# A change to a kernel

A Trainium2 kernel in raw Bass. Each change is traced through the code before it is run; then its result is given, and at the end why.

## The inputs

From the reference program:

~~~python
kernel_name = 'mk_perceiver_d1_seqx_r2_9a9e29'
~~~

The reference program's inputs, by name, type and shape:

~~~text
x: float32 [16, 64, 512]
ctx_1024: float32 [16, 1601, 512]
L0_xattn_Wq: float32 [512, 512]
L0_xattn_bq: float32 [512]
L0_xattn_Wk: float32 [512, 512]
L0_xattn_bk: float32 [512]
L0_xattn_Wv: float32 [512, 512]
L0_xattn_bv: float32 [512]
L0_attn_c_attn_w: float32 [1536, 512]
L0_attn_c_attn_b: float32 [1536]
L0_attn_q2l_w: float32 [32, 32]
L0_attn_q2l_b: float32 [32]
L0_attn_kv2l_w: float32 [32, 32]
L0_attn_kv2l_b: float32 [32]
L0_attn_l2o_w: float32 [32, 32]
L0_attn_l2o_b: float32 [32]
L0_attn_wqk_w: float32 [32, 32]
L0_attn_wqk_b: float32 [32]
L0_attn_cproj_w: float32 [512, 512]
L0_attn_cproj_b: float32 [512]
L0_ffn_W1: float32 [2048, 512]
L0_ffn_b1: float32 [2048]
L0_ffn_W2: float32 [512, 2048]
L0_ffn_b2: float32 [512]
~~~

## The kernel

This version passes the check below. Parts that the changes do not touch are left out, as marked.

~~~python
from collections import namedtuple
from contextlib import ExitStack
import numpy as np
from concourse import mybir
ALU = mybir.AluOpType
ACT = mybir.ActivationFunctionType
F32 = mybir.dt.float32
BF16 = mybir.dt.bfloat16
F8 = mybir.dt.float8e4
AX_X = mybir.AxisListType.X
P = 128
B, T, D = 16, 64, 512
S = 1601
PAIR = 2
NP = B // PAIR
KC = D // P
H, HD = 16, 32
GH = P // HD
F = 4 * D
FT = S // P
REM = S - FT * P
NT = FT + 1
GT = 2
NG = FT // GT + 1
LOADS = [(0, 4), (4, 8), (8, 12), (12, 13)]
SCALAR_GROUPS = (0, 2, 3, 4, 5, 6)
XSCALE = float(D) ** -0.5
ASCALE = float(HD) ** -0.5
EPS = 1e-5
QB = 127.0
ROUND = 12582912.0
NEG = -1e30
FfnBuffers = namedtuple("FfnBuffers", "hidden hq hq_t xq xq_t")
def group_tiles(g):
    return list(range(GT * g, min(GT * g + GT, NT)))
def group_cols(g):
    return GT * P if g < NG - 1 else REM
def rows_of(t):
    return P if t < FT else REM
def build(nc, x, ctx, xWq, xbq, xWk, xbk, xWv, xbv, caw, cab, q2lw, q2lb, kv2lw, kv2lb,
          l2ow, l2ob, wqkw, wqkb, cpw, cpb, W1, b1, W2, b2, ident_in, rope_in, mask_in, out):
# ... lines 42 to 45 left out
    with ExitStack() as stack:
        def sb(name, shape, dt=F32):
            return stack.enter_context(nc.sbuf_tensor(name, shape, dt))
        signals = {}
        def sem(name):
            if name not in signals:
                signals[name] = stack.enter_context(nc.semaphore(name))
            return signals[name]
        def nth(pair, per, k):
            return pair * per + (k + 1)
        ctx_nat = sb("ctx_nat", [P, PAIR, NT, D])
        ctx_t = sb("ctx_t", [P, PAIR * 2 * KC * GT * P])
# ... lines 58 to 81 left out
        blat_row = sb("blat_row", [P, 3 * D])
        bv_row = sb("bv_row", [P, D])
        bout_row = sb("bout_row", [P, D])
        b2_row = sb("b2_row", [P, D])
        kb_row = sb("kb_row", [P, D])
        mask = sb("mask", [P, T])
        ident = sb("ident", [P, P])
        ident_b = sb("ident_b", [P, P], BF16)
        rope = sb("rope", [P, 2, HD])
        small = sb("small", [P, 128])
        psum = stack.enter_context(nc.psum_tensor("psum", [P, 8, 512], F32))
        banks = [psum[:, n, :] for n in range(8)]
        tr_banks, s_banks, d_banks = banks[0:4], banks[4:6], banks[6:8]
        v_bank = tr_banks[3]
        def ctx_t_of(b, g):
            w = KC * GT * P
            at = (b * 2 + g % 2) * w
            return ctx_t[:, at:at + w].rearrange("p (k s) -> p k s", k=KC)
        p_t = ctx_t[:, 0:NT * P].rearrange("p (j q) -> p j q", j=NT)
        y_n = scores[:, 0:D]
        y_t = xn_t
        q_lat, k_lat, rope_tmp = arena_a[:, 0:D], arena_a[:, D:2 * D], arena_a[:, 2 * D:4 * D]
        att = arena_a[:, 0:H * T].rearrange("p (h k) -> p h k", h=H)
        att_two = arena_a[:, 0:H * T].rearrange("p (m k) -> p m k", k=2 * T)
        k_bd = arena_b[:, :].rearrange("p (c g k) -> p c g k", c=KC, g=GH)
        att_t = arena_b[:, 0:H // 2 * P].rearrange("p (m q) -> p m q", m=H // 2)
        q_rt = x1n_t
        def ffn_buffers(c):
            free = ctx_nat[:, :, :, :].rearrange("p b j d -> p (b j d)")
            first, second = (arena_a, arena_b) if c else (free[:, 0:F], free[:, F:2 * F])
            bf = second[:, 0:F].bitcast(BF16)
            return FfnBuffers(hidden=first[:, 0:F], hq=bf[:, 0:F], hq_t=bf[:, F:2 * F].rearrange("p (k q) -> p k q", q=P),
                              xq=bf[:, F:F + D], xq_t=bf[:, F + D:F + 2 * D].rearrange("p (k q) -> p k q", k=KC))
        ya_t = qf_t
        def flat_(t):
            return t[:, :, :].rearrange("p k n -> p (k n)")
        def col(n, w=1):
            return small[:, n:n + w]
        ln_cols = {1: 0, 2: 16, 3: 32}
        c_dot, m_grp, m_row, m_neg, e_bias, e_sum, e_rec = 48, 49, 56, 57, 58, 59, 60
        h_max, h_am, h_rec, h_rs, h_sc, x_am, x_rec, x_rs, x_sc = 61, 65, 66, 67, 68, 69, 70, 71, 72
        a_neg, a_sum = 73, 89
        q_bias, bqbk, half, wqkb_col, w1s, w2s = 105, 109, 110, 111, 112, 113
        t1, t1n, t2, t2n = 114, 115, 116, 117
        slots = [ctx_nat[:, :, :, :].rearrange("p b j d -> p (b j d)")[:, n * 2048:(n + 1) * 2048] for n in range(6)]
        slots += [ctx_t[:, n * 2048:(n + 1) * 2048] for n in range(2)]
        slots = [s.rearrange("p (k n) -> p k n", k=KC) for s in slots]
        bd_nat = arena_a[:, 0:4 * P].rearrange("p (m n) -> p m n", m=4)
        bd_t = arena_a[:, 4 * P:6 * P].rearrange("p (m n) -> p m n", m=2)
        bk_wide = arena_a[:, 6 * P:10 * P].rearrange("p (k n) -> p k n", k=KC)
        l2ob_wide = arena_a[:, 10 * P:11 * P]
        cab_wide = scores[:, 0:3 * KC * P].rearrange("p (k n) -> p k n", k=3 * KC)
        ones = x2n[:, P:2 * P]
        cols_in = x2n[:, 0:32]
        lat_rows = x2n[:, 32:96]
        cpb_row = y_out
        cp_t = arena_b[:, :].rearrange("p (k n) -> p k n", k=KC)
        abs_sum = x2n[:, 2 * P:2 * P + 16]
        abs_tot = x2n[:, 2 * P + 16:2 * P + 18]
        wsc = x2n[:, 2 * P + 18:2 * P + 22]
        abs_junk = x1n[:, :].bitcast(BF16)
        stages = [arena_a, arena_b]
        neg_part = [x2[:, :].bitcast(BF16), y_out[:, :].bitcast(BF16)]
        tern = [v_bd[:, 0, :, :, :].rearrange("p m e l -> p (m e l)").bitcast(BF16), flat_(qf_t).bitcast(BF16), flat_(x1n_t).bitcast(BF16), x1n[:, :].bitcast(BF16)]
        WQ, WK, WV, CP, CA = 0, 1, 2, 3, 4
        slot_of = [6, 7, 0, 3, 4, 2, 5] + [1, 6, 7, 1, 6, 7, 1, 6]
        blocks = [xWq, xWk, xWv, cpw] + [caw[r * D:(r + 1) * D, :] for r in range(3)]
        blocks += [W1[n * D:(n + 1) * D, :] for n in range(4)]
        blocks += [W2[:, n * D:(n + 1) * D] for n in range(4)]
        FFN0 = 7
        made = [("fold", m) for m in range(KC)] + [("kb", 0), ("cols", 0)]
        made += [("wv", k) for k in range(KC)] + [("cp", k) for k in range(KC)] + [("bd", 0)]
        made += [("lat", n) for n in range(3 * KC)] + [("blat", r) for r in range(3)]
        made += [("wout", c) for c in range(KC)] + [("bout", 0)]
        PIECES = 16
        def evac_engine(u):
            return {"bd": 0, "cols": 1, "kb": 0, "blat": 1, "bout": 1}.get(made[u][0], u % 2)
        def made_count(name, n):
            u = made.index((name, n))
            return sum(evac_engine(v) == evac_engine(u) for v in range(u + 1))
        pro_full = [sem("pro_full_act"), sem("pro_full_dve")]
        pro_free = [sem("pro_free_act"), sem("pro_free_dve")]
        totals = [sum(evac_engine(u) == e for u in range(len(made))) for e in (0, 1)]
        def wait_made(eng, name, n):
            u = made.index((name, n))
            eng.wait_ge(pro_free[evac_engine(u)], made_count(name, n))
        tail_uses = ["f_xqt"] + [f"f_h{n}" for n in range(4)] + ["a_xt", "f_hqt0", "f_hqt1", "f_o",
                     "a_q", "a_k", "a_qt", "a_kt", "a_qf"] + [f"a_s{n}" for n in range(2)] + [
                     f"a_pt{n}" for n in range(2)] + ["a_y", "a_o"]
        last_uses = ["a_xt", "a_q", "a_k", "f_xqt"] + [f"f_h{n}" for n in range(4)] + [
            "a_qt", "a_kt", "a_qf", "a_s0", "a_s1", "f_hqt0", "f_hqt1", "f_o", "a_pt0", "a_pt1", "a_y", "a_o"]
        def tail_bank(name):
            return d_banks[tail_uses.index(name) % 2]
        def flat(t):
            return t[:, :, :].rearrange("p k n -> p (k n)")
        def made_dst(kind, n):
            if kind == "fold":
                return wqk_fold[:, n, :]
            if kind == "kb":
                return kb_row[:, :]
            if kind == "wv":
                return wv_t[:, n, :]
            if kind == "cp":
                return cp_t[:, n, :]
            if kind == "lat":
                return wlat_t[:, n % KC, (n // KC) * D:(n // KC + 1) * D]
            if kind == "wout":
                return wout_t[:, n, :]
            raise AssertionError(kind)
        def tern_dst(n):
            blk, part = divmod(n, 2)
            if blk < 4:
                at = blk * D + part * D // 2
                return w1_t[:, :, at:at + D // 2]
            return w2_t[:, (blk - 4) * 4:(blk - 3) * 4, part * D // 2:(part + 1) * D // 2]
        def tern_bank(n):
            return d_banks[n % 2].bitcast(BF16).rearrange("p (m n) -> p m n", m=KC)
        def copy_group(eng, b, g):
            w = len(group_tiles(g))
            r = rows_of(group_tiles(g)[-1])
            at = psum[:, 2 * b:2 * b + w, :].rearrange("p t (k s) -> p k t s", k=KC)[:, :, :, 0:r]
            to = ctx_t_of(b, g)[:, :, :].rearrange("p k (t s) -> p k t s", s=P)[:, :, 0:w, 0:r]
            if w == 1:
                at, to = at[:, :, 0, :], to[:, :, 0, :]
            return eng.activation(to, at, ACT.Copy) if eng is nc.scalar else eng.tensor_copy(to, at)
        def copy_keys(eng, g):
            r = slice(g * HD, (g + 1) * HD)
            to, at = k_bd[r, :, g, :], tail_bank("a_kt")[r, :].rearrange("p (k q) -> p k q", k=KC)
            return eng.activation(to, at, ACT.Copy) if eng is nc.scalar else eng.tensor_copy(to, at)
        def copy_probs(eng, n):
            t0, t1_ = 4 * n, min(4 * n + 4, NT)
            r = rows_of(t1_ - 1)
            to = p_t[0:r, t0:t1_, :].rearrange("p j q -> p (j q)")
            at = tr_banks[n][0:r, 0:(t1_ - t0) * P]
            return eng.activation(to, at, ACT.Copy) if eng is nc.scalar else eng.tensor_copy(to, at)
        block = stack.enter_context(nc.Block())
        @block.sync
        def _(sp):
            def load_block(n):
                sp.dma_start(slots[slot_of[n]], blocks[n].rearrange("(k p) n -> p k n", p=P)).then_inc(sem(f"slot_in{slot_of[n]}"), 16)
            def load_ctx_of(i, q, b):
                t0, t1_ = LOADS[q]
                if q < len(LOADS) - 1:
                    sp.dma_start(ctx_nat[:, b, t0:t1_, :], ctx_full[i, b, :, t0:t1_, :]).then_inc(sem(f"ctx_in{q}"), 16)
                else:
                    sp.dma_start(ctx_nat[0:REM, b, t0, :], ctx_rest[i, b]).then_inc(sem(f"ctx_in{q}"), 16)
            def load_ctx(i, q):
                for b in range(PAIR):
                    load_ctx_of(i, q, b)
            for k in range(KC):
                for n in (WQ, WK):
                    sp.dma_start(slots[slot_of[n]][:, k, :], blocks[n][k * P:(k + 1) * P, :]).then_inc(sem(f"fold_in{k}"), 16)
            sp.dma_start(x_in[:, :], x_pairs[0]).then_inc(sem("x_in"), 16)
            for n in range(WV, FFN0 + 1):
                load_block(n)
            wait_made(sp, "fold", KC - 1)
            wait_made(sp, "kb", 0)
            load_block(FFN0 + 1)
            wait_made(sp, "cols", 0)
            load_block(FFN0 + 2)
            wait_made(sp, "wv", KC - 1)
            wait_made(sp, "wv", KC - 2)
            load_ctx_of(0, 0, 0)
            for n in range(3, 8):
                sp.wait_ge(sem("abs_sum"), 2 * (n - 2))
                load_block(FFN0 + n)
                if n == 4:
                    wait_made(sp, "lat", KC - 1)
                    wait_made(sp, "lat", KC - 2)
                    load_ctx_of(0, 0, 1)
            wait_made(sp, "lat", 3 * KC - 1)
            wait_made(sp, "lat", 3 * KC - 2)
            load_ctx_of(0, 1, 1)
            sp.wait_ge(sem("abs_sum"), 14)
            load_ctx_of(0, 1, 0)
            wait_made(sp, "bout", 0)
            wait_made(sp, "wout", KC - 1)
            wait_made(sp, "wout", KC - 2)
            sp.sem_inc(sem("stored"), 16)
            def load_x(i):
                sp.wait_ge(sem("c_xn"), i + 1)
                sp.wait_ge(sem("c_xb"), i + 1)
                sp.dma_start(x_in[:, :], x_pairs[i + 1]).then_inc(sem("x_in"), 16)
            for n in range(8):
                if n == 2:
                    load_ctx(0, 2)
                    load_ctx(0, 3)
                    load_x(0)
                if n >= 2:
                    sp.wait_ge(sem("tern_made"), 2 * (n - 1))
                sp.dma_start(stages[n % 2][:, :].rearrange("p (k n) -> p k n", k=KC),
                             blocks[FFN0 + n].rearrange("(k p) n -> p k n", p=P)).then_inc(sem(f"stage_in{n % 2}"), 16)
            def body(i, c, a, f):
                if c is True:
                    load_x(i)
                if f:
                    sp.wait_ge(sem("f_o_free"), i - 1)
                    sp.dma_start(out_pairs[i - 2], y_out[:, :]).then_inc(sem("stored"), 16)
                if c and c != "last":
                    for q in range(len(LOADS)):
                        sp.wait_ge(sem(f"c_pv{q}"), i + 1)
                        load_ctx(i + 1, q)
            body(0, "first", False, False)
            body(1, True, True, False)
            with sp.Fori(2, NP - 1) as i:
                body(i, True, True, True)
            body(NP - 1, "last", True, True)
            body(NP, False, True, True)
            body(NP + 1, False, False, True)
            sp.wait_ge(sem("stored"), 16 * (NP + 1))
        @block.gpsimd
        def _(pool):
            nc.gpsimd.memset(arena_a[:, 0:4 * P], 0.0).then_inc(sem("bd_zero"), 1)
            nc.gpsimd.memset(ones, 1.0).then_inc(sem("ones"), 1)
            nc.gpsimd.memset(col(half), -0.5).then_inc(sem("half"), 1)
            pool.wait_ge(sem("bd_zero"), 1)
            for m, w in enumerate((q2lw, kv2lw, wqkw, l2ow)):
                for g in range(GH):
                    pool.dma_start(bd_nat[g * HD:(g + 1) * HD, m, g * HD:(g + 1) * HD], w).then_inc(sem("bd_in"), 16)
            pool.wait_ge(sem("half"), 1)
            def rsqrt(n, value):
                pool.wait_ge(sem(f"ln{n}_var"), value)
                nc.gpsimd.tensor_tensor(col(ln_cols[n] + 9), col(ln_cols[n] + 8), col(half), ALU.pow).then_inc(sem(f"ln{n}_rstd"), 1)
            rsqrt(1, 1)
            def body(i, c, a, f):
                if a and not f and c:
                    pool.wait_ge(sem("tern_turned"), PIECES)
                    nc.gpsimd.memset(v_bd[:, :, :, :, :], 0.0).then_inc(sem("v_zero"), 1)
                if a and not c:
                    rsqrt(2, i)
                    pool.wait_ge(sem("a_y"), i - 1)
                    nc.gpsimd.memset(arena_b[:, :], 0.0).then_inc(sem("a_zero"), 1)
                    pool.wait_ge(sem("c_x1n"), i)
                    nc.gpsimd.tensor_tensor(x1[:, :], x1[:, :], bout_row[:, :], ALU.add).then_inc(sem("c_x1b"), 1)
                    rsqrt(3, i - 1)
                    pool.wait_ge(sem("a_x2n"), i - 1)
                    nc.gpsimd.tensor_tensor(x2[:, :], x2[:, :], b2_row[:, :], ALU.add).then_inc(sem("a_x2b"), 1)
                    return
                if f:
                    rsqrt(3, i - 1)
                if a:
                    rsqrt(2, i)
                if f:
                    pool.wait_ge(sem("a_x2n"), i - 1)
                    nc.gpsimd.tensor_tensor(x2[:, :], x2[:, :], b2_row[:, :], ALU.add).then_inc(sem("a_x2b"), 1)
                if a:
                    pool.wait_ge(sem("c_x1n"), i)
                    nc.gpsimd.tensor_tensor(x1[:, :], x1[:, :], bout_row[:, :], ALU.add).then_inc(sem("c_x1b"), 1)
                if c:
                    if c != "first":
                        pool.wait_ge(sem("c_x1"), i)
                    else:
                        pool.wait_ge(sem("rows_in"), 16 * 8)
                    pool.wait_ge(sem("c_xn"), i + 1)
                    nc.gpsimd.tensor_tensor(xb[:, :], x_in[:, :], bv_row[:, :], ALU.add).then_inc(sem("c_xb"), 1)
                    if c != "last":
                        rsqrt(1, i + 2)
                if a:
                    if f:
                        pool.wait_ge(sem("f_o"), i - 1)
                    else:
                        pool.wait_ge(sem("tern_made"), PIECES)
                    pool.sem_inc(sem("pool_passed"), 1)
                    nc.gpsimd.memset(arena_b[:, :], 0.0).then_inc(sem("a_zero"), 1)
            body(0, "first", False, False)
            body(1, True, True, False)
            with pool.Fori(2, NP - 1) as i:
# ... lines 349 to 353 left out
        def _(pe):
            def transposes(bank, src, width):
                for n in range(width // P):
                    mm = nc.tensor.transpose(bank[:, n * P:(n + 1) * P], src(n), ident[:, :])
                return mm
            def product(bank, lhs, rhs, k=KC):
                for n in range(k):
                    mm = nc.tensor.matmul(bank, lhs(n), rhs(n), start=(n == 0), stop=(n == k - 1))
                return mm
            def staged(n):
                return slots[slot_of[n]]
            def loaded(n):
                pe.wait_ge(sem(f"slot_in{slot_of[n]}"), 16)
            for u, (kind, n) in enumerate(made):
                bank = banks[u % 8]
# ... lines 369 to 390 left out
                elif kind in ("wv", "cp"):
                    if kind == "wv" and n == 0:
                        pe.wait_ge(sem("ident_in"), 16)
                        pe.wait_ge(sem("ident_b"), 1)
                    s = WV if kind == "wv" else CP
                    loaded(s)
                    mm = transposes(bank, lambda v: staged(s)[:, v, n * P:(n + 1) * P], D)
                elif kind == "lat":
                    r, m = divmod(n, KC)
                    loaded(CA + r)
# ... lines 401 to 404 left out
                elif kind == "blat":
                    pe.wait_ge(sem("wide"), 1)
                    for c in range(KC):
                        mm = nc.tensor.matmul(bank[:, c * P:(c + 1) * P], cab_wide[:, n * KC + c, :],
                                              bd_t[:, min(n, 1), :], start=True, stop=True)
                elif kind == "wout":
                    wait_made(pe, "cp", KC - 1)
                    wait_made(pe, "cp", KC - 2)
                    mm = nc.tensor.matmul(bank[:, :], bd_nat[:, 3, :], cp_t[:, n, :], start=True, stop=True)
                elif kind == "bout":
                    mm = product(bank[:, :], lambda k: l2ob_wide, lambda k: cp_t[:, k, :])
                mm.then_inc(pro_full[evac_engine(u)], 1)
            for e in (0, 1):
                pe.wait_ge(pro_free[e], totals[e])
            def body(i, c, a, f):
                def claim(name):
                    n = tail_uses.index(name)
                    order = last_uses if a and not c else tail_uses
                    before = [u for u in order[:order.index(name)]
                              if tail_uses.index(u) % 2 == n % 2 and (a if u[0] == "a" else f)]
                    if before:
                        last = before[-1]
# ... lines 427 to 431 left out
                        elif last[:3] == "a_s":
                            pe.wait_ge(sem("a_s_free"), nth(i - 1, 2, int(last[3])))
                        else:
                            pe.wait_ge(sem(last + "_free"), i - 1 if last[0] == "f" else i)
                    return tail_bank(name)
                def tern_turn(count=1):
                    for _ in range(count if c == "first" else 0):
                        n = next(pieces)
                        pe.wait_ge(sem("tern_made"), n + 1)
# ... lines 441 to 448 left out
                def ctx_transposes(g):
                    if not c:
                        return
                    for b in range(PAIR):
                        if g > 0:
                            pe.wait_ge(sem(f"c_ctxt_{b}"), nth(i, NG, g - 1))
                        for t in group_tiles(g):
                            if b == 0:
                                for q, (t0, _) in enumerate(LOADS):
                                    if t == t0:
                                        pe.wait_ge(sem(f"ctx_in{q}"), (i + 1) * 32)
                            r = rows_of(t)
                            bank = tr_banks[2 * b + t % GT]
                            for k in range(KC):
                                mm = nc.tensor.transpose(bank[:, k * P:k * P + r], ctx_nat[0:r, b, t, k * P:(k + 1) * P],
                                                         ident[0:r, 0:r])
                        mm.then_inc(sem(f"c_tr_{b}"), 1)
# ... lines 466 to 480 left out
                def c_xnt():
                    pe.wait_ge(sem("c_xn"), i + 1)
                    if c != "first":
                        pe.wait_ge(sem("c_x1"), i)
                    transposes(s_banks[1], lambda k: xn[:, k * P:(k + 1) * P], D).then_inc(sem("c_xt"), 1)
                def c_query():
                    pe.wait_ge(sem("c_xt_free"), i + 1)
                    for m in range(KC):
                        mm = product(s_banks[0][:, m * P:(m + 1) * P], lambda k: wqk_fold[:, k, m * P:(m + 1) * P],
                                     lambda k: xn_t[:, k, :])
                    mm.then_inc(sem("c_q"), 1)
# ... lines 492 to 512 left out
                def c_yt():
                    pe.wait_ge(sem("c_yn"), i + 1)
                    transposes(tr_banks[0], lambda k: y_n[:, k * P:(k + 1) * P], D).then_inc(sem("c_yt"), 1)
                def c_wv():
                    pe.wait_ge(sem("c_yt_free"), i + 1)
                    product(s_banks[1][:, :], lambda k: y_t[:, k, :], lambda k: wv_t[:, k, :]).then_inc(sem("c_o"), 1)
                def f_xqt():
                    bank = claim("f_xqt")[:, :].bitcast(BF16)
                    pe.wait_ge(sem("a_xq"), i - 1)
                    for k in range(KC):
                        mm = nc.tensor.transpose(bank[:, k * P:(k + 1) * P], buf.xq[:, k * P:(k + 1) * P], ident_b[:, :])
                    mm.then_inc(sem("f_xqt"), 1)
                def f_hidden():
                    pe.wait_ge(sem("f_xqt_free"), i - 1)
                    for n in range(4):
                        bank = claim(f"f_h{n}")
                        pe.sem_inc(sem("pe_passed"), 1)
                        product(bank[:, :], lambda k: buf.xq_t[:, k, :],
                                lambda k: w1_t[:, k, n * D:(n + 1) * D]).then_inc(sem("f_h"), 1)
                def f_hqt():
                    pe.wait_ge(sem("f_hq"), i - 1)
                    for n in range(2):
                        bank = claim(f"f_hqt{n}")[:, :].bitcast(BF16)
                        for k in range(8):
                            at = (8 * n + k) * P
                            mm = nc.tensor.transpose(bank[:, k * P:(k + 1) * P], buf.hq[:, at:at + P], ident_b[:, :])
                        mm.then_inc(sem(f"f_hqt{n}"), 1)
                def f_o():
                    bank = claim("f_o")
                    for n in range(2):
                        pe.wait_ge(sem(f"f_hqt{n}_free"), i - 1)
                    pe.sem_inc(sem("pe_passed"), 1)
                    product(bank[:, :], lambda k: buf.hq_t[:, k, :], lambda k: w2_t[:, k, :], F // P).then_inc(sem("f_o"), 1)
                def a_xt():
                    bank = claim("a_xt")
                    pe.wait_ge(sem("c_x1n"), i)
                    transposes(bank, lambda k: x1n[:, k * P:(k + 1) * P], D).then_inc(sem("a_xt"), 1)
                def a_lat(name, r):
                    bank = claim(name)
                    pe.wait_ge(sem("a_xt_free"), i)
                    product(bank[:, :], lambda k: x1n_t[:, k, :],
                            lambda k: wlat_t[:, k, r * D:(r + 1) * D]).then_inc(sem(name), 1)
# ... lines 555 to 565 left out
                def a_turn(name, src):
                    bank = claim(name)
                    pe.wait_ge(sem("a_rope"), i)
                    transposes(bank, lambda k: src[:, k * P:(k + 1) * P], D).then_inc(sem(name), 1)
                def a_qf():
                    bank = claim("a_qf")
                    pe.wait_ge(sem("a_qt_free"), i)
                    for k in range(KC):
                        mm = nc.tensor.matmul(bank[:, k * P:(k + 1) * P], wqk_bd[:, :], q_rt[:, k, :], start=True, stop=True)
                    mm.then_inc(sem("a_qf"), 1)
                def a_scores():
                    pe.wait_ge(sem("a_qf_free"), i)
                    for n in range(2):
                        pe.wait_ge(sem(f"a_kt{n}_free"), i)
                    w = GH * T
                    for n in range(KC):
                        if n % 2 == 0:
                            bank = claim(f"a_s{n // 2}")
                        for b in range(PAIR):
                            at = bank[b * T:(b + 1) * T, n % 2 * w:(n % 2 + 1) * w].rearrange("p (g k) -> p g k", g=GH)
                            mm = nc.tensor.matmul(at, qf_t[:, n, b * T:(b + 1) * T], k_bd[:, n, :, b * T:(b + 1) * T],
                                                  start=True, stop=True)
                        if n % 2:
                            mm.then_inc(sem("a_s"), 1)
                def a_probs():
                    pe.wait_ge(sem("a_norm"), i)
                    for n in range(2):
                        bank = claim(f"a_pt{n}")
                        transposes(bank, lambda k: att_two[:, 4 * n + k, :], D).then_inc(sem(f"a_pt{n}"), 1)
                def a_y():
                    bank = claim("a_y")
                    for n in range(2):
                        pe.wait_ge(sem(f"a_pt{n}_free"), i)
                    for k in range(KC):
                        for b in range(PAIR):
                            for e in range(2):
                                two = 2 * k + e
                                at = k * P + b * T
                                mm = nc.tensor.matmul(bank[e * T:(e + 1) * T, at:at + T],
                                                      v_bd[:, b, two, :, :].rearrange("p e l -> p (e l)"),
                                                      att_t[:, two, b * T:(b + 1) * T], start=True, stop=True)
                    mm.then_inc(sem("a_y"), 1)
                def a_o():
                    bank = claim("a_o")
                    pe.wait_ge(sem("a_y_free"), i)
                    product(bank[:, :], lambda k: ya_t[:, k, :], lambda k: wout_t[:, k, :]).then_inc(sem("a_o"), 1)
                pieces = iter(range(PIECES))
                buf = ffn_buffers(c)
                if not c and a:
                    a_xt()
                    a_lat("a_q", 0)
                    a_lat("a_k", 1)
                    f_xqt()
                    a_values()
                    f_hidden()
                    a_turn("a_qt", q_lat)
                    a_turn("a_kt", k_lat)
                    a_qf()
                    a_scores()
                    f_hqt()
                    f_o()
                    a_probs()
                    a_y()
                    a_o()
                    return
                ctx_transposes(0)
                if c:
                    c_xnt()
                ctx_transposes(1)
                if c == "first":
                    pe.wait_ge(sem("abs_sum"), PIECES)
                    pe.wait_ge(sem("ones"), 1)
                    nc.tensor.matmul(d_banks[0][:, 0:PIECES], ones, abs_sum, start=True, stop=True).then_inc(sem("w_sum"), 1)
                if c:
                    c_query()
                ctx_transposes(2)
                if f:
                    f_xqt()
                ctx_scores(0)
                tern_turn()
                if f:
                    f_hidden()
                ctx_scores(1)
                tern_turn()
                ctx_transposes(3)
                ctx_scores(2)
                tern_turn(2)
                ctx_transposes(4)
                if a:
                    a_xt()
                ctx_scores(3)
                tern_turn(2)
                if f:
                    f_hqt()
                ctx_transposes(5)
                tern_turn(2)
                if f:
                    f_o()
                if a:
                    a_lat("a_q", 0)
                    a_lat("a_k", 1)
                ctx_scores(4)
                tern_turn()
                ctx_transposes(6)
                ctx_scores(5)
                tern_turn()
                ctx_scores(6)
                tern_turn(2)
                if a:
                    a_values()
                    a_turn("a_qt", q_lat)
                    a_turn("a_kt", k_lat)
                if c:
                    c_probs()
                if a:
                    a_qf()
                    a_scores()
                if c:
                    c_values()
                tern_turn(2)
                if a:
                    a_probs()
                if c:
                    c_yt()
                tern_turn(2)
                if a:
                    a_y()
                if c:
                    c_wv()
                if a:
                    a_o()
            body(0, "first", False, False)
            pe.wait_ge(sem("tern_out"), PIECES)
            body(1, True, True, False)
            with pe.Fori(2, NP - 1) as i:
                body(i, True, True, True)
            body(NP - 1, "last", True, True)
            body(NP, False, True, True)
            body(NP + 1, False, False, True)
        @block.scalar
        def _(act):
            def load(dst, src, signal):
                act.dma_start(dst, src).then_inc(sem(signal), 16)
            def row(src, parts=P):
                return src.rearrange("(a n) -> a n", a=1).to_broadcast([parts, src.shape[0]])
            with nc.allow_non_contiguous_dma(reason="bias vectors as columns"):
                load(cols_in[:, 0:4], xbq.rearrange("(k p) -> p k", p=P), "bqk_in")
                load(cols_in[:, 4:8], xbk.rearrange("(k p) -> p k", p=P), "bqk_in")
                load(ident[:, :], ident_in, "ident_in")
                load(rope[:, :, :], rope_in, "consts_in")
                load(mask[:, :], mask_in, "consts_in")
                load(cols_in[:, 8:20], cab.rearrange("(k p) -> p k", p=P), "cols_in")
                for g in range(GH):
                    load(cols_in[g * HD:(g + 1) * HD, 20:21], l2ob.rearrange("(p a) -> p a", a=1), "cols_in")
                    load(small[g * HD:(g + 1) * HD, wqkb_col:wqkb_col + 1], wqkb.rearrange("(p a) -> p a", a=1), "cols_in")
            load(lat_rows[:, 0:HD], row(q2lb), "rows_in")
            load(lat_rows[:, HD:2 * HD], row(kv2lb), "rows_in")
            load(bv_row[:, :], row(xbv), "rows_in")
            load(cpb_row[:, :], row(cpb), "rows_in")
            load(b2_row[:, :], row(b2), "rows_in")
            for n in range(3):
                load(b1_row[:, n * 768:min(F, (n + 1) * 768)], row(b1[n * 768:min(F, (n + 1) * 768)]), "rows_in")
            def abs_block(n):
                slot = slot_of[FFN0 + n]
                act.wait_ge(sem(f"slot_in{slot}"), 16 * slot_of[WV:FFN0 + n + 1].count(slot))
                for m in (2 * n, 2 * n + 1):
                    if m:
                        act.wait_ge(sem("abs_sum"), m)
                    at = slots[slot][:, :, :].rearrange("p k n -> p (k n)")[:, m % 2 * 1024:(m % 2 + 1) * 1024]
                    nc.scalar.activation(abs_junk, at, ACT.Abs, accum_out=abs_sum[:, m:m + 1]).then_inc(sem("abs_sum"), 1)
            abs_at = {("lat", 0): 0, ("lat", 3): 1, ("lat", 6): 2, ("lat", 9): 3, ("wout", 0): 4, ("wout", 1): 5,
                      ("wout", 2): 6, ("bout", 0): 7}
            for u, (kind, n) in enumerate(made):
                if (kind, n) in abs_at:
                    abs_block(abs_at[kind, n])
                if evac_engine(u):
                    continue
                bank = banks[u % 8]
                act.wait_ge(pro_full[0], made_count(kind, n))
                if kind == "bd":
                    nc.scalar.activation(bd_t[:, :, :].rearrange("p m n -> p (m n)"), bank[:, 0:2 * P], ACT.Copy)
                    done = nc.scalar.activation(wqk_bd[:, :], bank[:, 2 * P:3 * P], ACT.Copy)
                else:
                    done = nc.scalar.activation(made_dst(kind, n), bank[:, :], ACT.Copy)
                done.then_inc(pro_free[0], 1)
            def body(i, c, a, f):
                def ctx_out(g):
                    if not c:
                        return
                    if g >= 2:
                        act.wait_ge(sem("c_s"), nth(i, NG, g - 2))
                    for b in range(PAIR):
                        if b == 0 or g in SCALAR_GROUPS:
                            act.wait_ge(sem(f"c_tr_{b}"), nth(i, NG, g))
                            copy_group(nc.scalar, b, g).then_inc(sem(f"c_ctxt_{b}"), 1)
                def tern_out(count):
                    for _ in range(count if c == "first" else 0):
                        n = next(pieces)
                        act.wait_ge(sem("tern_turned"), n + 1)
                        nc.scalar.activation(tern_dst(n), tern_bank(n), ACT.Copy, saturate=False).then_inc(sem("tern_out"), 1)
                def hidden_gelu():
                    for n in range(4):
                        act.wait_ge(sem("f_h_free"), nth(i - 2, 4, n))
                        part = buf.hidden[:, n * D:(n + 1) * D]
                        nc.scalar.activation(part, part, ACT.Gelu).then_inc(sem("f_gelu"), 1)
                def hq_out():
                    act.wait_ge(sem("f_hqt0"), i - 1)
                    nc.scalar.activation(buf.hq_t[:, 0:8, :].rearrange("p k q -> p (k q)"), tail_bank("f_hqt0")[:, :].bitcast(BF16),
                                         ACT.Copy).then_inc(sem("f_hqt0_free"), 1)
                def xt_out():
                    act.wait_ge(sem("a_xt"), i)
                    nc.scalar.activation(flat(x1n_t), tail_bank("a_xt")[:, :], ACT.Copy).then_inc(sem("a_xt_free"), 1)
                def query_key_out():
                    act.wait_ge(sem("a_qt"), i)
                    nc.scalar.activation(flat(q_rt), tail_bank("a_qt")[:, :], ACT.Copy).then_inc(sem("a_qt_free"), 1)
                    act.wait_ge(sem("a_kt"), i)
                    act.wait_ge(sem("a_zero"), i)
                    for g in range(2):
                        done = copy_keys(nc.scalar, g)
                    done.then_inc(sem("a_kt0_free"), 1)
                def qf_out():
                    act.wait_ge(sem("a_qf"), i)
                    nc.scalar.activation(flat(qf_t), tail_bank("a_qf")[:, :], ACT.Identity,
                                         bias=col(wqkb_col)).then_inc(sem("a_qf_free"), 1)
                def att_exp():
                    act.wait_ge(sem("a_max"), i)
                    for h in range(H):
                        done = nc.scalar.activation(att[:, h, :], att[:, h, :], ACT.Exp, bias=col(a_neg + h),
                                                    accum_out=col(a_sum + h))
                    done.then_inc(sem("a_exp"), 1)
                def att_out():
                    act.wait_ge(sem("a_pt0"), i)
                    nc.scalar.activation(att_t[:, 0:4, :].rearrange("p m q -> p (m q)"), tail_bank("a_pt0")[:, :],
                                         ACT.Copy).then_inc(sem("a_pt0_free"), 1)
                def y_out_of_psum():
                    act.wait_ge(sem("a_y"), i)
                    nc.scalar.activation(flat(ya_t), tail_bank("a_y")[:, :], ACT.Copy).then_inc(sem("a_y_free"), 1)
                pieces = iter(range(PIECES))
                buf = ffn_buffers(c)
                if not c and a:
                    xt_out()
                    query_key_out()
                    qf_out()
                    hidden_gelu()
                    att_exp()
                    hq_out()
                    att_out()
                    y_out_of_psum()
                    return
                ctx_out(0)
                if c:
                    act.wait_ge(sem("c_xt"), i + 1)
                    nc.scalar.activation(flat(xn_t), s_banks[1][:, :], ACT.Copy).then_inc(sem("c_xt_free"), 1)
                ctx_out(1)
                ctx_out(2)
                tern_out(2)
                if f:
                    hidden_gelu()
                ctx_out(3)
                tern_out(2)
                ctx_out(4)
                tern_out(2)
                if a:
                    xt_out()
                if f:
                    hq_out()
                ctx_out(5)
                tern_out(3)
                ctx_out(6)
                tern_out(1)
                if c:
                    act.wait_ge(sem("c_bias"), i + 1)
                    nc.scalar.activation(scores[:, :], scores[:, :], ACT.Exp, bias=col(e_bias), scale=XSCALE,
                                         accum_out=col(e_sum)).then_inc(sem("c_exp"), 1)
                tern_out(2)
                if a:
                    query_key_out()
                if c:
                    act.wait_ge(sem("c_pt0"), i + 1)
                    copy_probs(nc.scalar, 0).then_inc(sem("c_pt0_free"), 1)
                if a:
                    qf_out()
                if c:
                    act.wait_ge(sem("c_pt2"), i + 1)
                    copy_probs(nc.scalar, 2).then_inc(sem("c_pt2_free"), 1)
                tern_out(2)
                if a:
                    att_exp()
                    att_out()
                if c:
                    act.wait_ge(sem("c_yt"), i + 1)
                    nc.scalar.activation(flat(y_t), tr_banks[0][:, :], ACT.Copy).then_inc(sem("c_yt_free"), 1)
                tern_out(2)
                if a:
                    y_out_of_psum()
            body(0, "first", False, False)
            body(1, True, True, False)
            with act.Fori(2, NP - 1) as i:
                body(i, True, True, True)
            body(NP - 1, "last", True, True)
            body(NP, False, True, True)
            body(NP + 1, False, False, True)
        @block.vector
        def _(dve):
            vec = nc.vector
            def over_rows(ap, n):
                return ap.unsqueeze(2).to_broadcast([P, ap.shape[1], n])
            def per_head(ap, m):
                return ap.unsqueeze(1).to_broadcast([P, m, ap.shape[1]])
            def step(done, name, pair, per, k):
                done.then_inc(sem(name), 1)
                dve.wait_ge(sem(name), nth(pair, per, k))
            def moments(n, src, value):
                at = ln_cols[n]
                step(vec.bn_stats(col(at, 6), src), f"ln{n}_step", value - 1, 2, 0)
                dve.sem_inc(sem("dve_passed"), 1)
                step(vec.bn_aggr(col(at + 6, 2), col(at, 6)), f"ln{n}_step", value - 1, 2, 1)
                vec.tensor_scalar(col(at + 8), col(at + 7), EPS, None, ALU.add).then_inc(sem(f"ln{n}_var"), 1)
            def normalise(n, src, dst, value, done):
                at = ln_cols[n]
                dve.wait_ge(sem(f"ln{n}_rstd"), value)
                vec.tensor_scalar(dst, src, col(at + 6), col(at + 9), ALU.subtract, ALU.mult).then_inc(sem(done), 1)
            def layer_norm(n, src, dst, value, done):
                moments(n, src, value)
                normalise(n, src, dst, value, done)
            def quantize(name, per, k, src, dst, am, rec, rs, sc, wcol, pair, done):
                step(vec.tensor_scalar(col(am), col(am), EPS, None, ALU.max), name, pair, per, k)
                vec.tensor_scalar(col(sc), col(am), col(wcol), None, ALU.mult)
                step(vec.reciprocal(col(rec), col(am)), name, pair, per, k + 1)
                step(vec.tensor_scalar(col(rs), col(rec), QB, None, ALU.mult), name, pair, per, k + 2)
                step(vec.tensor_scalar(src, src, col(rs), ROUND, ALU.mult, ALU.add), name, pair, per, k + 3)
                vec.tensor_scalar(dst, src, ROUND, QB, ALU.subtract, ALU.min).then_inc(sem(done), 1)
# ... lines 898 to 918 left out
            for u, (kind, n) in enumerate(made):
# ... lines 920 to 922 left out
                dve.wait_ge(pro_full[1], made_count(kind, n))
                if kind in ("blat", "bout"):
                    dve.wait_ge(sem("rows_in"), 16 * 8)
                if kind == "blat":
                    at = min(n, 1) * HD
                    done = vec.tensor_tensor(blat_row[:, n * D:(n + 1) * D].rearrange("p (h l) -> p h l", l=HD),
                                             bank.rearrange("p (h l) -> p h l", l=HD),
                                             per_head(lat_rows[:, at:at + HD], H), ALU.add)
                elif kind == "bout":
                    done = vec.tensor_tensor(bout_row[:, :], bank, cpb_row[:, :], ALU.add)
                elif kind == "cols":
                    vec.tensor_copy(col(q_bias, KC), bank[:, 0:KC])
                    done = vec.tensor_copy(col(bqbk), bank[:, KC:KC + 1])
                else:
                    done = vec.tensor_copy(made_dst(kind, n), bank)
                done.then_inc(pro_free[1], 1)
            def weight_scales():
                dve.wait_ge(sem("w_sum"), 1)
                vec.tensor_reduce(abs_tot, d_banks[0][:, 0:PIECES].rearrange("p (w m) -> p w m", w=2), AX_X,
                                  ALU.add).then_inc(sem("w_scale"), 1)
                dve.wait_ge(sem("w_scale"), 1)
# ... lines 944 to 951 left out
            def body(i, c, a, f):
                def ctx_out(g):
                    if c and g not in SCALAR_GROUPS:
                        dve.wait_ge(sem("c_tr_1"), nth(i, NG, g))
                        copy_group(vec, 1, g).then_inc(sem("c_ctxt_1"), 1)
                def scores_out(g):
                    if c:
                        at = GT * P * g
                        w = group_cols(g)
                        dve.wait_ge(sem("c_s"), nth(i, NG, g))
                        vec.tensor_scalar(scores[:, at:at + w], s_banks[g % 2][:, 0:w], 1.0, None, ALU.mult, ALU.max,
                                          accum_out=col(m_grp + g)).then_inc(sem("c_s_free"), 1)
                def x_quant():
                    dve.wait_ge(sem("a_x2n"), i - 1)
                    step(vec.tensor_reduce(col(x_am), x2n[:, :], AX_X, ALU.max, apply_absolute_value=True),
                         "f_step", i - 2, 11, 0)
                    quantize("f_step", 11, 1, x2n[:, :], buf.xq, x_am, x_rec, x_rs, x_sc, w1s, i - 2, "a_xq")
                def xq_out():
                    dve.wait_ge(sem("f_xqt"), i - 1)
                    vec.tensor_copy(flat(buf.xq_t), tail_bank("f_xqt").bitcast(BF16)[:, 0:D]).then_inc(sem("f_xqt_free"), 1)
                def hidden_out(n):
                    if f:
                        dve.wait_ge(sem("f_h"), nth(i - 2, 4, n))
                        vec.scalar_tensor_tensor(buf.hidden[:, n * D:(n + 1) * D], tail_bank(f"f_h{n}"), col(x_sc),
                                                 b1_row[:, n * D:(n + 1) * D], ALU.mult, ALU.add).then_inc(sem("f_h_free"), 1)
                def hidden_max():
                    for n in range(4):
                        dve.wait_ge(sem("f_gelu"), nth(i - 2, 4, n))
                        last = vec.tensor_reduce(col(h_max + n), buf.hidden[:, n * D:(n + 1) * D], AX_X, ALU.max,
                                                 apply_absolute_value=True)
                    step(last, "f_step", i - 2, 11, 5)
                def hidden_quant():
                    step(vec.tensor_reduce(col(h_am), col(h_max, 4), AX_X, ALU.max), "f_step", i - 2, 11, 6)
                    quantize("f_step", 11, 7, buf.hidden, buf.hq, h_am, h_rec, h_rs, h_sc, w2s, i - 2, "f_hq")
                def hq_out():
                    dve.wait_ge(sem("f_hqt1"), i - 1)
                    vec.tensor_copy(buf.hq_t[:, 8:16, :].rearrange("p k q -> p (k q)"),
                                    tail_bank("f_hqt1").bitcast(BF16)).then_inc(sem("f_hqt1_free"), 1)
                def result():
                    dve.wait_ge(sem("f_o"), i - 1)
                    dve.wait_ge(sem("a_x2b"), i - 1)
                    dve.wait_ge(sem("stored"), i * 16 - 16)
                    vec.scalar_tensor_tensor(y_out[:, :], tail_bank("f_o"), col(h_sc), x2[:, :], ALU.mult,
                                             ALU.add).then_inc(sem("f_o_free"), 1)
                def query_key_out():
                    for n, name in enumerate(("a_q", "a_k")):
                        dve.wait_ge(sem(name), i)
                        vec.tensor_tensor(arena_a[:, n * D:(n + 1) * D], tail_bank(name), blat_row[:, n * D:(n + 1) * D],
                                          ALU.add).then_inc(sem(name + "_free"), 1)
# ... lines 1001 to 1024 left out
                def keys_out():
                    dve.wait_ge(sem("a_kt"), i)
                    dve.wait_ge(sem("a_zero"), i)
                    for g in range(2, GH):
                        done = copy_keys(vec, g)
                    done.then_inc(sem("a_kt1_free"), 1)
                def att_max():
                    for n in range(2):
                        dve.wait_ge(sem("a_s"), nth(i - 1, 2, n))
                        vec.scalar_tensor_tensor(att[:, 8 * n:8 * n + 8, :], tail_bank(f"a_s{n}").rearrange("p (h k) -> p h k", h=8),
                                                 ASCALE, per_head(mask[:, :], 8), ALU.mult, ALU.add).then_inc(sem("a_s_free"), 1)
                    dve.wait_ge(sem("a_s_free"), nth(i - 1, 2, 1))
                    vec.tensor_reduce(col(a_neg, H), att, AX_X, ALU.max, negate=True).then_inc(sem("a_max"), 1)
                def att_norm():
                    dve.wait_ge(sem("a_exp"), i)
                    step(vec.reciprocal(col(a_sum, H), col(a_sum, H)), "a_step", i - 1, 2, 1)
                    vec.tensor_tensor(att, att, over_rows(col(a_sum, H), T), ALU.mult).then_inc(sem("a_norm"), 1)
                def att_out():
                    dve.wait_ge(sem("a_pt1"), i)
                    vec.tensor_copy(att_t[:, 4:8, :].rearrange("p m q -> p (m q)"),
                                    tail_bank("a_pt1")).then_inc(sem("a_pt1_free"), 1)
                def add_x2():
                    dve.wait_ge(sem("a_o"), i)
                    dve.wait_ge(sem("c_x1b"), i)
                    step(vec.tensor_tensor(x2[:, :], tail_bank("a_o"), x1[:, :], ALU.add), "a_o_free", i - 1, 1, 0)
                def ternary(count):
                    for _ in range(count if c == "first" else 0):
                        make_tern(next(pieces))
                pieces = iter(range(PIECES))
                buf = ffn_buffers(c)
                if not c and a:
# ... lines 1056 to 1083 left out
                ctx_out(1)
                if c == "first":
                    weight_scales()
                if f:
# ... lines 1088 to 1129 left out
                if a:
                    rotate()
                else:
                    scores_out(4)
                scores_out(5)
# ... lines 1135 to 1162 left out
                if c:
                    dve.wait_ge(sem("c_o"), i + 1)
                    dve.wait_ge(sem("c_xb"), i + 1)
                    step(vec.tensor_tensor(x1[:, :], s_banks[1], xb[:, :], ALU.add), "c_x1", i, 1, 0)
            body(0, "first", False, False)
            body(1, True, True, False)
            with dve.Fori(2, NP - 1) as i:
# ... lines 1170 to 1173 left out
NAMES = ["x", "ctx_1024", "L0_xattn_Wq", "L0_xattn_bq", "L0_xattn_Wk", "L0_xattn_bk", "L0_xattn_Wv", "L0_xattn_bv",
# ... lines 1175 to 1177 left out
def shape_constants():
    inv_freq = 1.0 / 10000.0 ** (np.arange(0, HD, 2, dtype=np.float32) / np.float32(HD))
    freqs = np.outer(np.arange(T, dtype=np.float32), inv_freq.astype(np.float32))
    cos = np.repeat(np.cos(freqs), 2, axis=1)
    sin = np.repeat(np.sin(freqs), 2, axis=1) * np.tile([-1.0, 1.0], HD // 2)
    rope = np.tile(np.stack([cos, sin], axis=1), (PAIR, 1, 1)).astype(np.float32)
    seen = np.arange(T)[None, :] <= np.arange(P)[:, None] % T
    return {"ident": np.eye(P, dtype=np.float32), "rope": rope, "mask": np.where(seen, 0.0, NEG).astype(np.float32)}
def kernel(**inputs):
    import concourse.bacc as bacc
    from concourse.bass_utils import run_bass_kernel_spmd
    nc = bacc.Bacc("TRN2", target_bir_lowering=False, num_devices=1)
    given = {n: np.ascontiguousarray(inputs[n]) for n in NAMES}
    given.update(shape_constants())
    args = [nc.dram_tensor("in_" + n, a.shape, F32, kind="ExternalInput").ap() for n, a in given.items()]
    out = nc.dram_tensor("out", (B, T, D), F32, kind="ExternalOutput").ap()
    build(nc, *args, out)
    r = run_bass_kernel_spmd(nc, [{"in_" + n: a for n, a in given.items()}], core_ids=[0])
    return r.results[0]["out"]
~~~

## The check

Each version is built for the chip and then run in the instruction-level simulator with its race detector on. The run must end, and the outputs must be finite and agree with the reference within bounds. A version can fail by a data race, a semaphore race, a deadlock, NaN or inf, wrong values, a read of memory that it has not written, or a refusal by the build. The simulator fills memory that was never written with NaN and refuses most reads of bytes that still belong to an earlier tile.

## Change 1, to the kernel above

~~~diff
--- before.py
+++ after.py
@@ -144,7 +144,7 @@
         neg_part = [x2[:, :].bitcast(BF16), y_out[:, :].bitcast(BF16)]
         tern = [v_bd[:, 0, :, :, :].rearrange("p m e l -> p (m e l)").bitcast(BF16), flat_(qf_t).bitcast(BF16), flat_(x1n_t).bitcast(BF16), x1n[:, :].bitcast(BF16)]
         WQ, WK, WV, CP, CA = 0, 1, 2, 3, 4
-        slot_of = [6, 7, 0, 3, 4, 2, 5] + [1, 6, 7, 1, 6, 7, 1, 6]
+        slot_of = [6, 7, 0, 3, 4, 2, 5] + [1, 6, 7, 1, 6, 7, 1, 2]
         blocks = [xWq, xWk, xWv, cpw] + [caw[r * D:(r + 1) * D, :] for r in range(3)]
         blocks += [W1[n * D:(n + 1) * D, :] for n in range(4)]
         blocks += [W2[:, n * D:(n + 1) * D] for n in range(4)]
@@ -243,7 +243,11 @@
             wait_made(sp, "wv", KC - 2)
             load_ctx_of(0, 0, 0)
             for n in range(3, 8):
-                sp.wait_ge(sem("abs_sum"), 2 * (n - 2))
+                if n < 7:
+                    sp.wait_ge(sem("abs_sum"), 2 * (n - 2))
+                else:
+                    wait_made(sp, "lat", 2 * KC - 1)
+                    wait_made(sp, "lat", 2 * KC - 2)
                 load_block(FFN0 + n)
                 if n == 4:
                     wait_made(sp, "lat", KC - 1)
@@ -264,6 +268,7 @@
                 sp.dma_start(x_in[:, :], x_pairs[i + 1]).then_inc(sem("x_in"), 16)
             for n in range(8):
                 if n == 2:
+                    sp.wait_ge(sem("abs_sum"), PIECES)
                     load_ctx(0, 2)
                     load_ctx(0, 3)
                     load_x(0)
@@ -632,12 +637,12 @@
                 if c:
                     c_xnt()
                 ctx_transposes(1)
+                if c:
+                    c_query()
                 if c == "first":
                     pe.wait_ge(sem("abs_sum"), PIECES)
                     pe.wait_ge(sem("ones"), 1)
                     nc.tensor.matmul(d_banks[0][:, 0:PIECES], ones, abs_sum, start=True, stop=True).then_inc(sem("w_sum"), 1)
-                if c:
-                    c_query()
                 ctx_transposes(2)
                 if f:
                     f_xqt()
@@ -733,8 +738,7 @@
                         act.wait_ge(sem("abs_sum"), m)
                     at = slots[slot][:, :, :].rearrange("p k n -> p (k n)")[:, m % 2 * 1024:(m % 2 + 1) * 1024]
                     nc.scalar.activation(abs_junk, at, ACT.Abs, accum_out=abs_sum[:, m:m + 1]).then_inc(sem("abs_sum"), 1)
-            abs_at = {("lat", 0): 0, ("lat", 3): 1, ("lat", 6): 2, ("lat", 9): 3, ("wout", 0): 4, ("wout", 1): 5,
-                      ("wout", 2): 6, ("bout", 0): 7}
+            abs_at = {("lat", 0): 0, ("lat", 3): 1, ("lat", 6): 2, ("lat", 9): 3, ("wout", 0): 4}
             for u, (kind, n) in enumerate(made):
                 if (kind, n) in abs_at:
                     abs_block(abs_at[kind, n])
@@ -748,6 +752,7 @@
                 else:
                     done = nc.scalar.activation(made_dst(kind, n), bank[:, :], ACT.Copy)
                 done.then_inc(pro_free[0], 1)
+            abs_block(5)
             def body(i, c, a, f):
                 def ctx_out(g):
                     if not c:
@@ -816,7 +821,11 @@
                 if c:
                     act.wait_ge(sem("c_xt"), i + 1)
                     nc.scalar.activation(flat(xn_t), s_banks[1][:, :], ACT.Copy).then_inc(sem("c_xt_free"), 1)
+                if c == "first":
+                    abs_block(6)
                 ctx_out(1)
+                if c == "first":
+                    abs_block(7)
                 ctx_out(2)
                 tern_out(2)
                 if f:
~~~

### Trace

1. The hunks, in order.
- `slot_of`: the last entry, FFN block 7 (index 14), goes from slot 6 to slot 2.
- SP load loop: for n = 7 the wait `abs_sum >= 10` becomes waits for lat 7 and lat 6.
- SP stage loop, n == 2: adds `abs_sum >= 16` before `load_ctx(0, 2)`.
- PE body: `c_query()` moves ahead of the `w_sum` matmul (bank 4 against bank 6).
- ACT `abs_at`: loses blocks 5, 6 and 7.
- ACT: `abs_block(5)` goes after the prologue loop, `abs_block(6)` after the `c_xt` copy in body 0, and `abs_block(7)` after `ctx_out(1)`.

2. Slot geometry. A slot is 2048 floats, four tiles of 512. With b*13+t as the tile index, slot 0 is b0 t0-3, slot 1 is b0 t4-7, slot 2 is b0 t8-11, slot 3 is b0 t12 and b1 t0-2, slot 4 is b1 t3-6, and slot 5 is b1 t7-10. `ctx_t` has 4096 floats: slot 6 is all of b0, slot 7 all of b1, each with two halves of 1024 by group parity. The FFN blocks now take 1, 6, 7, 1, 6, 7, 1, 2.

3. Does the load of block 7 overwrite slot 2 while CA1 is still read? CA1 is index 5 and serves lat 4 to 7. The SP waits with `wait_made(sp, "lat", 2 * KC - 1)` and `2 * KC - 2`, lat 7 and lat 6. Lat units alternate between the evacuating engines, so both counters are covered, and each evacuation follows its PE work through `pro_full`. The Trainium skill's TensorE page says matmuls complete in program order, so lat 4 and 5 are done too. The lat body is partly left out, but its `loaded(CA + r)` identifies the slot. The overwrite is ordered.

4. Are the slot counts right? `16 * slot_of[WV:FFN0 + n + 1].count(slot)` for n = 7 counts slot 2 at index 5 and index 14: 32. For n = 6, slot 1 appears at n = 0, 3, 6: 48. For n = 4 and 5, slots 6 and 7 give 32, as WQ and WK lie outside the slice and use `fold_in`. Could PE's `slot_in2 >= 16` be met by the second DMA's increments? That DMA is issued only after lat 7, which lies behind PE's wait. No mixing.

5. Who overwrites slot 2 next? `load_ctx(0, 2)` writes b0 t8-11, exactly slot 2. The SP now has `sp.wait_ge(sem("abs_sum"), PIECES)` directly before it, and the sixteenth increment is on the last Abs of block 7. Its b1 part (tile indices 21-24) lies in slot 5 and beyond, released by the earlier lat 11 and lat 10 waits. The stage loads n = 0 and 1 go to the arenas and touch no slot.

6. Slot 1: `load_ctx_of(0, 1, 0)` writes b0 t4-7 and still waits `abs_sum >= 14`. Pieces 12 and 13 belong to block 6, so the wait still names the right reader, although it now comes later.

7. Slots 6 and 7 against `ctx_out(0)`. Block 4 (slot 6) is summed before wout 0 and block 5 (slot 7) before the body, both on ACT. `ctx_out(0)` writes the first halves on the same queue, later. The PSUM page calls ScalarE a strict FIFO. In more detail, piece 11 begins with a wait for 11, so piece 10, which reads `ctx_t[2048:3072]`, has finished before b1 g0 is written there. Blocks 6 and 7 read `ctx_nat` only, so running them after `ctx_out` has begun takes nothing from `ctx_t`.

8. The sharper case is group 1, b = 1, copied by DVE into `ctx_t[3072:4096]`, the very bytes of piece 11. Is DVE ordered after it? ACT executes piece 11, then `copy_group(nc.scalar, 1, 0)` with `c_ctxt_1`; PE waits `c_ctxt_1 >= 1` before group 1, b 1; its transposes raise `c_tr_1` to 2; DVE waits `nth(0, 7, 1)` = 2. The chain leans on ACT completing in FIFO order, which the kernel also uses where one increment on the second copy covers both copies in "bd". The chain closes.

9. Can the prologue stall? SP n = 3, 4, 5, 6 wait for 2, 4, 6, 8, supplied by blocks 0 to 3 at lat 0, 3, 6, 9. Block 4 at wout 0 needs the n = 4 load, behind abs 4. Lat 2 and 3 gate n = 5, not block 3. `abs_block(5)` needs the n = 5 load, behind abs 6. PE's `totals` waits depend only on `pro_free` increments, issued before `abs_block(5)`. No cycle.

10. Can body 0 stall? PE transposes groups 0 and 1 (tiles 0-3) need, of the context loads, only `ctx_in0 >= 32`, whose loads precede the late waits. ACT does `ctx_out(0)`, `c_xt`, block 6, `ctx_out(1)`, block 7. Block 6 needs the n = 6 load (abs 8), block 7 the n = 7 load; neither needs body progress. PE then does `c_query`, which needs `c_xt_free`, issued before block 6, then waits for 16. Only after that does it want group 2, with `ctx_in1 >= 32` behind abs 14. ACT's `ctx_out(2)` waits for `c_s` after block 7. DVE runs `ctx_out(1)` before `weight_scales`; PE needs that copy first for group 2. Parts of DVE's body are left out, but moving `c_query` earlier adds no wait on it. SP's abs 16 precedes `ctx_in2`, first wanted at group 4. Everything advances.

11. Scratch lifetime: `abs_junk` is `x1n`, also `tern[3]`, and `abs_sum` is in `x2n`. Ternary work uses the scales that follow `w_sum`, and `w_sum` follows abs 16; `make_tern` itself is left out. In body 0 a and f are False, so the attention and FFN users of `x1n` and `x2n` are absent. Successive Abs writes to the junk are separated by `act.wait_ge(sem("abs_sum"), m)`, including 12 at block 6 and 14 at block 7.

12. Banks: `c_query` uses bank 4 and the sum matmul bank 6; PE's `totals` waits released both from the prologue. The Abs instructions keep their operands and types. The sum still adds all sixteen columns, so values are unchanged.

13. No fault stands on the printed lines. The riskiest access is the context load over slot 2, closed by the new abs 16 wait; next is DVE's group 1 write over piece 11, closed by the `c_ctxt_1` and `c_tr_1` chain. The forecast is that the check is passed.

Verdict before the run: it passes the check (chance of passing: 90 in 100).

### Result

The version passed the check.

## Why change 1 passed

A near version failed with a data race:

~~~text
RaceCondition: Single-core race (core 0)
WRITE(ctx_t) without proper synchronization with prior op WRITE(ctx_t) that updates slot_in6 to 48, but this WRITE only waited on slot_in6 >= 32. The prior op is SDMA packets on HWDGE queue of SP (qSPDynamicHW) engines 0,1,2,3,4,5,6,7,8,9,10,11,12,13,14,15 (#23 on engine 0).
Prior Instruction I-87 :  SP DMACopy wait:S[abs_sum]>=10 out=[dt.float32@ctx_t_set:[[4096, 128], [512, 4], [1, 512]]] in=[dt.float32@in_L0_ffn_W2_set+1536:[[2048, 128], [262144, 4], [1, 512]]] queue=qSPDynamicHW mode=Copy oob_is_err=True cce_op=AluOpType.bypass single_packet=False ant_dge_precooked=True  update:S[slot_in6]+=16
[cut]
~~~

From that version to this one:

~~~diff
--- before.py
+++ after.py
@@ -145,5 +145,5 @@
         tern = [v_bd[:, 0, :, :, :].rearrange("p m e l -> p (m e l)").bitcast(BF16), flat_(qf_t).bitcast(BF16), flat_(x1n_t).bitcast(BF16), x1n[:, :].bitcast(BF16)]
         WQ, WK, WV, CP, CA = 0, 1, 2, 3, 4
-        slot_of = [6, 7, 0, 3, 4, 2, 5] + [1, 6, 7, 1, 6, 7, 1, 6]
+        slot_of = [6, 7, 0, 3, 4, 2, 5] + [1, 6, 7, 1, 6, 7, 1, 2]
         blocks = [xWq, xWk, xWv, cpw] + [caw[r * D:(r + 1) * D, :] for r in range(3)]
         blocks += [W1[n * D:(n + 1) * D, :] for n in range(4)]
@@ -244,5 +244,9 @@
             load_ctx_of(0, 0, 0)
             for n in range(3, 8):
-                sp.wait_ge(sem("abs_sum"), 2 * (n - 2))
+                if n < 7:
+                    sp.wait_ge(sem("abs_sum"), 2 * (n - 2))
+                else:
+                    wait_made(sp, "lat", 2 * KC - 1)
+                    wait_made(sp, "lat", 2 * KC - 2)
                 load_block(FFN0 + n)
                 if n == 4:
@@ -265,4 +269,5 @@
             for n in range(8):
                 if n == 2:
+                    sp.wait_ge(sem("abs_sum"), PIECES)
                     load_ctx(0, 2)
                     load_ctx(0, 3)
~~~

The place most easily broken is the first context copy into `ctx_t`. Taking `abs_at`'s `("bout", 0): 7` out of the prologue removes the ACT wait for block 7's DMA before `ctx_out(0)`; in the kernel before the change that wait was `slot_in6 >= 48`.

The near version kept block 7 in slot 6. Its message names I-87, the load of `W2` from column 1536 (FFN block 7), issued after `abs_sum >= 10` and raising `slot_in6` to 48. A later write to `ctx_t` had waited only for 32, block 4's count. That write is cut from the message; it is likely `copy_group` for batch 0, group 0, in `ctx_out(0)`.

Now `slot_of` ends in 2, so block 7 lands in `ctx_nat`. Slot 6's last load is block 4's, and ACT waits for its 32 before the body. The other two hunks suit the new slot: lat 7 and lat 6 release CA1's data before the load, and `sp.wait_ge(sem("abs_sum"), PIECES)` holds `load_ctx(0, 2)`, which overwrites b0 tiles 8 to 11, until block 7 is summed.

The deciding rule, from the message with the code: a write must be ordered after the completion of the latest DMA into those bytes, as by its own wait for the full count or through a chain of waits.

On a chip. No chip run of this version is shown, and a pass in the simulator leaves that open.

The trace in hindsight. Step 7 decided it: "Blocks 6 and 7 read `ctx_nat` only", so no late block meets `ctx_out` in `ctx_t`. With step 4's count of 32 for block 4, that closes the near version's race, though step 13 ranks the slot 2 overwrite first.

Step 12 is false in "The Abs instructions keep their operands": block 7's `at` now comes from `slots[2]`, formerly `slots[6]`; the summed values stay the same.

Step 3 infers the lat body from `loaded(CA + r)`, and steps 10 and 11 touch DVE and `make_tern` lines left out. The pass settles, for the simulator, the stall doubts of steps 9 and 10 and the accepted order of piece 11 before DVE's group 1 copy in step 8.

To carry over. When the consumer of a staged DMA is moved past code that reuses its buffer, a wait of the reusing write for the last DMA's full count ends the race between the two writes but is not enough, because the consumer would then read the new bytes. Send the load to a slot reused only after that consumer, as here.
